# Down projection turned to a transposed output with every unit split into float32r high and low parts, with SBUF regions shared to make room

A Trainium2 kernel in raw Bass, reviewed for correctness before it was run.

## The reference

~~~python
import numpy as np
import jax
import jax.numpy as jnp
def _softmax(x, axis=-1):
    return jax.nn.softmax(x, axis=axis)
def _gelu(x):
    return jax.nn.gelu(x, approximate=True)
def _silu(x):
    return jax.nn.silu(x)
def _sigmoid(x):
    return jax.nn.sigmoid(x)
def _layernorm(x, axis=-1, eps=1e-05):
    m = jnp.mean(x, axis=axis, keepdims=True)
    v = jnp.var(x, axis=axis, keepdims=True)
    return (x - m) / jnp.sqrt(v + eps)
def _scatter_add(tgt, idx, src, axis=0):
    return tgt.at[idx].add(src)
def _segment_sum(src, seg, n):
    return jax.ops.segment_sum(src, seg, n)
kernel_name = 'mk_adaln_ffn_d1_seqx_r8_c01dde'
def setup_inputs(seed: int=0):
    np.random.seed(seed)
    _w = jnp.asarray
    def _rec_inputs():
        import jax
        import jax.numpy as jnp
        _rk = jax.random.key(seed)
        x = -7.109e-05 + 0.9999 * jax.random.normal(jax.random.fold_in(_rk, 1), (32, 32, 256), jnp.float32)
        _lenS = 32 - jax.random.randint(jax.random.fold_in(_rk, 7), (32,), 0, max(1, 32 // 4) + 1, jnp.int32)
        _lenS2 = 32 - jax.random.randint(jax.random.fold_in(_rk, 8), (32,), 0, max(1, 32 // 4) + 1, jnp.int32)
        itok_B_1_198 = jax.random.randint(jax.random.fold_in(_rk, 11), (32,), 1, 199, jnp.int32)
        return (x, itok_B_1_198)
    x, itok_B_1_198 = _rec_inputs()
    def _L0_cond_setup():
        import jax, jax.numpy as jnp
        import numpy as np
        B, C, T = (128, 32, 256)
        S, D = (200, 32)
        key = jax.random.key(seed)
        k1, k2, k3 = jax.random.split(key, 3)
        x = jax.random.normal(k1, (B, C, T), dtype=jnp.float32)
        conditions = jax.random.randint(k2, (B,), 0, S, dtype=jnp.int64)
        weights = jax.random.normal(k3, (S, C, D), dtype=jnp.float32) / jnp.sqrt(jnp.float32(C))
        return {'x': x, 'conditions': conditions, 'weights': weights}
    _L0_cond_all = _L0_cond_setup()
    _L0_cond_in = {k: v for k, v in _L0_cond_all.items() if k in ('weights',)}
    del _L0_cond_all
    def _L0_ffn_setup():
        import jax, jax.numpy as jnp
        import numpy as np
        def _sparsify_2to4(h):
            B, S, I = h.shape
            g = h.reshape(B, S, I // 4, 4)
            a = jnp.abs(g)
            _, idx = jax.lax.top_k(a, 2)
            pos = jnp.arange(4)
            mask = (pos == idx[..., 0:1]) | (pos == idx[..., 1:2])
            return (g * mask.astype(g.dtype)).reshape(B, S, I)
        key = jax.random.key(seed)
        k1, k2, k3, k4 = jax.random.split(key, 4)
        B, S, H, I = (4, 256, 256, 1024)
        x = jax.random.normal(k1, (B, S, H), dtype=jnp.float32)
        w_gate = jax.random.normal(k2, (H, I), dtype=jnp.float32) / np.sqrt(H)
        w_up = jax.random.normal(k3, (H, I), dtype=jnp.float32) / np.sqrt(H)
        w_down = jax.random.normal(k4, (I, H), dtype=jnp.float32) / np.sqrt(I)
        return {'x': x, 'w_gate': w_gate, 'w_up': w_up, 'w_down': w_down}
    _L0_ffn_all = _L0_ffn_setup()
    _L0_ffn_in = {k: v for k, v in _L0_ffn_all.items() if k in ('w_gate', 'w_up', 'w_down')}
    del _L0_ffn_all
    return {'x': x, 'itok_B_1_198': itok_B_1_198, 'L0_cond_weights': _L0_cond_in['weights'], 'L0_ffn_w_gate': _L0_ffn_in['w_gate'], 'L0_ffn_w_up': _L0_ffn_in['w_up'], 'L0_ffn_w_down': _L0_ffn_in['w_down']}
def reference(x, itok_B_1_198, L0_cond_weights, L0_ffn_w_gate, L0_ffn_w_up, L0_ffn_w_down):
    import jax
    import jax.numpy as jnp
    def _L0_cond_ref(x, conditions, weights):
        import jax, jax.numpy as jnp
        import numpy as np
        B, C, T = (128, 32, 256)
        S, D = (200, 32)
        w = weights[conditions]
        return jnp.einsum('bct,bcd->bdt', x, w)
    def _L0_ffn_ref(x, w_gate, w_up, w_down):
        import jax, jax.numpy as jnp
        import numpy as np
        def _sparsify_2to4(h):
            B, S, I = h.shape
            g = h.reshape(B, S, I // 4, 4)
            a = jnp.abs(g)
            _, idx = jax.lax.top_k(a, 2)
            pos = jnp.arange(4)
            mask = (pos == idx[..., 0:1]) | (pos == idx[..., 1:2])
            return (g * mask.astype(g.dtype)).reshape(B, S, I)
        h = jax.nn.silu(jnp.einsum('bsh,hi->bsi', x, w_gate)) * jnp.einsum('bsh,hi->bsi', x, w_up)
        h_sparse = _sparsify_2to4(h)
        return jnp.einsum('bsi,ih->bsh', h_sparse, w_down)
    x = x + _L0_ffn_ref(_L0_cond_ref(x, itok_B_1_198, L0_cond_weights), L0_ffn_w_gate, L0_ffn_w_up, L0_ffn_w_down)
    return x
_drawn_inputs = setup_inputs
def setup_inputs(seed=0):
    import zlib
    import numpy as np
    out = dict(_drawn_inputs(seed))
    spreads = {}
    factors = {}
    for name, (base, spread) in spreads.items():
        noise = np.random.default_rng([zlib.crc32(name.encode()), seed]).standard_normal(out[name].shape)
        drawn = base * np.exp(spread * noise) if base else spread * noise
        out[name] = jnp.asarray(drawn.astype(out[name].dtype))
    for name, factor in factors.items():
        out[name] = (out[name] * factor).astype(out[name].dtype)
    return out
~~~

## The kernel before

This version passed the check below.

~~~python
import concourse.bass as bass
from concourse import mybir
from contextlib import ExitStack
NQ = 2
M = 4
CHUNKS = 4
def adaln_ffn(nc: bass.Bass, x: bass.AP, cond: bass.AP, table: bass.AP, w_gate: bass.AP,
              w_up: bass.AP, w_down: bass.AP, out: bass.AP):
    f32 = mybir.dt.float32
    f32r = mybir.dt.float32r
    bf16 = mybir.dt.bfloat16
    ALU = mybir.AluOpType
    ACT = mybir.ActivationFunctionType
    P = 128
    i32 = mybir.dt.int32
    B, C, T = x.shape
    D = C
    D8 = D // CHUNKS
    NB = P // C
    NG = B // NB
    KT = T // P
    NH = 2
    TH = B * D // NH
    GH = NG // NH
    UNITS = [(half, q) for half in range(NH) for q in range(NQ)]
    PAIRS = len(UNITS) * M
    RING = 3
    WARM_START = 15
    LAST = len(UNITS) - 1
    SPLIT = [0, 2]
    assert UNITS == [(0, 0), (0, 1), (1, 0), (1, 1)]
    DOWN_AFTER = {10: [(0, 0)], 12: [(1, 0)], 15: [(0, 1), (1, 1)]}
    HI, LO = 0, 1
    x_v = x.rearrange("(g b) c t -> (b c) g t", b=NB)
    out_v = out.rearrange("(g b) c t -> (b c) g t", b=NB)
    ctx = ExitStack()
    with ctx:
        def sb(name, shape, dt):
            return ctx.enter_context(nc.sbuf_tensor(name, shape, dt))
        def sem(name):
            return ctx.enter_context(nc.semaphore(name))
        x_sb = sb("x_sb", [P, NG, T], f32)
        cond_sb = sb("cond_sb", [P, 2], i32)
        rows_sb = sb("rows_sb", [P, 1], i32)
        raw_w = [sb("gate_raw", [P, NQ, KT, M * P], f32), sb("up_raw", [P, NQ, KT, M * P], f32)]
        down_raw = sb("down_raw", [P, NQ, M * T], f32)
        w_hl = [sb("gate_hl", [P, 2, NQ, KT, M, P], f32r), sb("up_hl", [P, 2, NQ, KT, M, P], f32r)]
        down_hl = sb("down_hl", [P, 2, M * T], f32r)
        h_hl = sb("h_hl", [P, len(SPLIT), 2, M, TH], f32r)
        y_hl = sb("y_hl", [P, 2, NH, KT, TH], f32r)
        warm = sb("warm", [P, TH], bf16)
        silu = sb("silu", [P, 3, TH], f32)
        h = sb("h", [P, len(UNITS), M, TH], f32)
        a = sb("a", [P, 2, M, TH], f32)
        mix_row = h[:, 1, 0, 0:D8 * C]
        mix_w = h[:, 1, 1, 0:NG * D]
        mix_diag = a[:, 1, 0:2].rearrange("p m t -> p (m t)").rearrange(
            "p (g b d) -> p g b d", g=NG, b=NB)
        far = sb("far", [P, 4, TH], bf16)
        near = sb("near", [P, 2, TH], bf16)
        sums = sb("sums", [P, M, TH], bf16)
        count = sb("count", [P, M, TH], bf16)
        ring = [ctx.enter_context(nc.psum_tensor(f"bank{i}", [P, TH], f32)) for i in range(2 * RING)]
        y_banks = ctx.enter_context(nc.psum_tensor("y_banks", [P, KT, TH], f32))
        cond_in = sem("cond_in")
        x_in = [sem(f"x_in{i}") for i in range(NH)]
        w_in = [[sem(f"gate_in{q}") for q in range(NQ)], [sem(f"up_in{q}") for q in range(NQ)]]
        first_in = sem("first_in")
        down_in = sem("down_in")
        gather_sent = sem("gather_sent")
        mix_in = sem("mix_in")
        rows_done = sem("rows_done")
        zero_done = sem("zero_done")
        transposed = sem("transposed")
        diag_done = sem("diag_done")
        diag_last_done = sem("diag_last_done")
        mixed = sem("mixed")
        y_hi = sem("y_hi")
        y_lo = sem("y_lo")
        w_hi = sem("w_hi")
        w_lo = sem("w_lo")
        pair_done = sem("pair_done")
        silu_done = sem("silu_done")
        h_done = sem("h_done")
        abs_done = sem("abs_done")
        chain = sem("chain")
        masked = sem("masked")
        down_done = sem("down_done")
        out_done = sem("out_done")
        down_hi = sem("down_hi")
        down_lo = sem("down_lo")
        h_hi = sem("h_hi")
        h_lo = sem("h_lo")
        warm_zero = sem("warm_zero")
        table_loaded = sem("table_loaded")
        stored = sem("stored")
        block = ctx.enter_context(nc.Block())
        def gate_bank(n):
            return ring[2 * (n % RING)]
        def up_bank(n):
            return ring[2 * (n % RING) + 1]
        def down_bank(g):
            return y_banks[:, g, 0:T] if g < 2 else ring[2 * ((PAIRS - RING + g // 2 - 1) % RING) + g % 2][:, 0:T]
        Y_PIECES = [(0, k, k + 1) for k in range(KT)] + [(1, 0, KT)]
        def diagonal_block(b, half):
            groups = slice(half * GH, (half + 1) * GH)
            return (mix_diag[b * C:(b + 1) * C, groups, b, :],
                    mix_w[b * C:(b + 1) * C].rearrange("c (g d) -> c g d", d=D)[:, groups, :])
        DVE_BLOCKS = NB - 1
        PIECES = [(0, w, k, k + 1) for w in range(2) for k in range(KT)] + \
                 [(q, w, 0, KT) for q in range(1, NQ) for w in range(2)]
        def pieces_until(q, w, k):
            return 1 + max(i for i, piece in enumerate(PIECES) if piece[:2] == (q, w) and piece[2] <= k)
        def raw_piece(q, w, k, end):
            return raw_w[w][:, q, k:end].rearrange("p k (j g) -> p k j g", j=M)
        @block.sync
        def _(sp):
            sp.dma_start(cond_sb[:], cond).then_inc(cond_in, 16)
            sp.wait_ge(gather_sent, 1)
            sp.dma_start(raw_w[1][:, 0], w_up[:, 0]).then_inc(w_in[1][0], 16)
            sp.dma_start(raw_w[0][:, 1], w_gate[:, 1]).then_inc(w_in[0][1], 16)
            sp.dma_start(raw_w[1][:, 1], w_up[:, 1]).then_inc(w_in[1][1], 16)
            sp.dma_start(x_sb[:, GH:NG, :], x_v[:, GH:NG, :]).then_inc(x_in[1], 16)
            sp.dma_start(down_raw[:], w_down).then_inc(down_in, 16)
            for g in range(NG):
                sp.wait_ge(out_done, g + 1)
                sp.dma_start(out_v[:, g, :], x_sb[:, g, :]).then_inc(stored, 16)
            sp.wait_ge(stored, 16 * NG)
        @block.gpsimd
        def _(pool):
            nc.gpsimd.memset(warm[:], 0.0).then_inc(warm_zero, 1)
            nc.gpsimd.memset(mix_diag, 0.0).then_inc(zero_done, 1)
            pool.wait_ge(cond_in, 16)
            nc.gpsimd.tensor_tensor(rows_sb[:], cond_sb[:, 0:1], cond_sb[:, 1:2], ALU.add).then_inc(rows_done, 1)
            pool.wait_ge(rows_done, 1)
            nc.gpsimd.indirect_dma_start(
                out=mix_row, out_offset=None, in_=table,
                in_offset=bass.IndirectOffsetOnAxis(ap=rows_sb[:], axis=0),
                engine_sem=gather_sent,
            ).then_inc(mix_in, 16)
        @block.scalar
        def _(act):
            act.dma_start(x_sb[:, 0:GH, :], x_v[:, 0:GH, :]).then_inc(x_in[0], 16)
            act.dma_start(raw_w[0][:, 0, 0], w_gate[:, 0, 0]).then_inc(first_in, 16)
            act.wait_ge(gather_sent, 1)
            act.dma_start(raw_w[0][:, 0, 1:], w_gate[:, 0, 1:]).then_inc(w_in[0][0], 16)
            def high_weights(q, w, k, end):
                act.wait_ge(first_in if (q, w, k) == (0, 0, 0) else w_in[w][q], 16)
                nc.scalar.activation(w_hl[w][:, HI, q, k:end], raw_piece(q, w, k, end), ACT.Copy).then_inc(w_hi, 1)
            def high_y(half, k, end):
                act.wait_ge(mixed, KT * half + end)
                nc.scalar.activation(y_hl[:, HI, half, k:end], y_banks[:, k:end], ACT.Copy).then_inc(y_hi, 1)
            def diagonal(half):
                act.wait_ge(transposed, 1)
                act.wait_ge(zero_done, 1)
                nc.scalar.activation(*diagonal_block(NB - 1, half), ACT.Copy).then_inc(diag_last_done, 1)
            def gate_silu(n):
                act.wait_ge(pair_done, n + 1)
                if n >= 3:
                    act.wait_ge(h_done, n - 2)
                nc.scalar.activation(silu[:, n % 3], gate_bank(n)[:], ACT.Silu).then_inc(silu_done, 1)
            def absolute(n):
                u, j = divmod(n, M)
                act.wait_ge(h_done, n + 1)
                if j == 0 and u >= 2:
                    act.wait_ge(masked, M * (u - 1))
                nc.scalar.activation(a[:, u % 2, j], h[:, u, j], ACT.Abs).then_inc(abs_done, 1)
            def high_down():
                act.wait_ge(down_in, 16)
                nc.scalar.activation(down_hl[:, HI], down_raw[:, 0], ACT.Copy).then_inc(down_hi, 1)
            def high_h(u, j):
                act.wait_ge(masked, M * u + j + 2)
                nc.scalar.activation(h_hl[:, SPLIT.index(u), HI, j:j + 2], h[:, u, j:j + 2],
                                     ACT.Copy).then_inc(h_hi, 1)
            act.wait_ge(warm_zero, 1)
            nc.scalar.activation(silu[:, 0, 0:2], warm[:, 0:2], ACT.Silu).then_inc(table_loaded, 1)
            high_weights(*PIECES[0])
            diagonal(0)
            for piece in PIECES[1:KT]:
                high_weights(*piece)
            for piece in Y_PIECES[:KT]:
                high_y(*piece)
            diagonal(1)
            for piece in PIECES[KT:]:
                high_weights(*piece)
            act.wait_ge(table_loaded, 1)
            for n in range(PAIRS):
                u, j = divmod(n, M)
                gate_silu(n)
                if u == 0:
                    absolute(n)
                elif j >= 1:
                    absolute(n - 1)
                if n == 1:
                    high_y(*Y_PIECES[KT])
                    high_down()
                if u == 1 and j == 2:
                    high_h(0, 0)
                elif u == 1 and j == 3:
                    high_h(0, 2)
                elif u == LAST and j == 3:
                    high_h(LAST - 1, 0)
                if u > 0 and j == M - 1:
                    absolute(n)
            high_h(LAST - 1, 2)
        @block.vector
        def _(dve):
            steps = [0]
            def step(instruction):
                steps[0] += 1
                instruction.then_inc(chain, 1)
            def settle():
                dve.wait_ge(chain, steps[0])
            def transpose_rows():
                dve.wait_ge(mix_in, 16)
                nc.vector.transpose(mix_w.rearrange("p (r e) -> p e r", e=D8),
                                    mix_row.rearrange("p (e c) -> p e c", e=D8)).then_inc(transposed, 1)
            def diagonal(half):
                dve.wait_ge(transposed, 1)
                dve.wait_ge(zero_done, 1)
                for b in range(DVE_BLOCKS):
                    nc.vector.tensor_copy(*diagonal_block(b, half)).then_inc(diag_done, 1)
            def low_weights(i):
                q, w, k, end = PIECES[i]
                dve.wait_ge(first_in if i == 0 else w_in[w][q], 16)
                dve.wait_ge(w_hi, i + 1)
                nc.vector.tensor_tensor(w_hl[w][:, LO, q, k:end], raw_piece(q, w, k, end),
                                        w_hl[w][:, HI, q, k:end].bitcast(f32), ALU.subtract).then_inc(w_lo, 1)
            def low_y(i):
                half, k, end = Y_PIECES[i]
                dve.wait_ge(mixed, KT * half + end)
                dve.wait_ge(y_hi, i + 1)
                nc.vector.tensor_tensor(y_hl[:, LO, half, k:end], y_banks[:, k:end],
                                        y_hl[:, HI, half, k:end].bitcast(f32), ALU.subtract).then_inc(y_lo, 1)
            def product(n):
                u, j = divmod(n, M)
                dve.wait_ge(silu_done, n + 1)
                nc.vector.tensor_tensor(h[:, u, j], up_bank(n)[:], silu[:, n % 3],
                                        ALU.mult).then_inc(h_done, 1)
            def compare_far(u):
                au = a[:, u % 2]
                dve.wait_ge(abs_done, M * (u + 1))
                settle()
                step(nc.vector.tensor_tensor(far.rearrange("p (i j) t -> p i j t", j=2),
                                             au[:, 0:2].unsqueeze(2).broadcast_to([P, 2, 2, TH]),
                                             au[:, 2:4].unsqueeze(1).broadcast_to([P, 2, 2, TH]), ALU.is_ge))
            def compare_near(u):
                au = a[:, u % 2]
                step(nc.vector.tensor_tensor(near[:], au[:, 0::2], au[:, 1::2], ALU.is_ge))
            def compare_early(j):
                if j == 2:
                    dve.wait_ge(abs_done, j)
                    step(nc.vector.tensor_tensor(near[:, 0], a[:, 0, 0], a[:, 0, 1], ALU.is_ge))
                dve.wait_ge(abs_done, j + 1)
                step(nc.vector.tensor_tensor(far[:, j - 2::2], a[:, 0, 0:2],
                                             a[:, 0, j:j + 1].broadcast_to([P, 2, TH]), ALU.is_ge))
                if j == 3:
                    step(nc.vector.tensor_tensor(near[:, 1], a[:, 0, 2], a[:, 0, 3], ALU.is_ge))
            def sum_up(u):
                settle()
                step(nc.vector.tensor_tensor(sums[:, 0:2], far[:, 0::2], far[:, 1::2], ALU.add))
                step(nc.vector.tensor_tensor(sums[:, 2:4], far[:, 0:2], far[:, 2:4], ALU.add))
            def tally(u):
                settle()
                if u >= 1:
                    dve.wait_ge(masked, M * u)
                step(nc.vector.tensor_tensor(count[:, 0::3], sums[:, 0::3], near[:], ALU.add))
                step(nc.vector.tensor_tensor(count[:, 1:3], sums[:, 1:3], near[:], ALU.subtract))
                settle()
            KEEPS = [(ALU.is_ge, 2.0), (ALU.is_ge, 1.0), (ALU.is_le, 0.0), (ALU.is_le, 1.0)]
            def mask(u, members):
                for j in members:
                    op, bound = KEEPS[j]
                    nc.vector.scalar_tensor_tensor(h[:, u, j], count[:, j], bound, h[:, u, j],
                                                   op, ALU.mult).then_inc(masked, 1)
            def low_down():
                dve.wait_ge(down_hi, 1)
                nc.vector.tensor_tensor(down_hl[:, LO], down_raw[:, 0], down_hl[:, HI].bitcast(f32),
                                        ALU.subtract).then_inc(down_lo, 1)
            def low_h(u, j):
                i = SPLIT.index(u)
                dve.wait_ge(masked, M * u + j + 2)
                dve.wait_ge(h_hi, (M * i + j) // 2 + 1)
                nc.vector.tensor_tensor(h_hl[:, i, LO, j:j + 2], h[:, u, j:j + 2],
                                        h_hl[:, i, HI, j:j + 2].bitcast(f32), ALU.subtract).then_inc(h_lo, 1)
            def output(g):
                dve.wait_ge(down_done, g + 1)
                nc.vector.tensor_tensor(x_sb[:, g, :], down_bank(g), x_sb[:, g, :],
                                        ALU.add).then_inc(out_done, 1)
            transpose_rows()
            diagonal(0)
            for i in range(KT):
                low_weights(i)
            for i in range(KT):
                low_y(i)
            diagonal(1)
            for i in range(KT, len(PIECES)):
                low_weights(i)
            for n in range(PAIRS):
                u, j = divmod(n, M)
                product(n)
                if u == 0:
                    if j == 1:
                        low_y(KT)
                    elif j == 2:
                        low_down()
                        compare_early(2)
                    elif j == 3:
                        compare_early(3)
                elif u == 1:
                    if j == 0:
                        sum_up(0)
                    elif j == 1:
                        tally(0)
                        mask(0, (0, 1))
                    elif j == 2:
                        mask(0, (2, 3))
                    elif j == 3:
                        low_h(0, 0)
                        low_h(0, 2)
                else:
                    if j == 0:
                        compare_far(u - 1)
                    elif j == 1:
                        compare_near(u - 1)
                        sum_up(u - 1)
                    elif j == 2:
                        tally(u - 1)
                        mask(u - 1, (0, 1))
                    elif j == 3:
                        mask(u - 1, (2, 3))
            low_h(LAST - 1, 0)
            compare_far(LAST)
            low_h(LAST - 1, 2)
            compare_near(LAST)
            sum_up(LAST)
            tally(LAST)
            mask(LAST, range(M))
            for g in range(NG):
                output(g)
        @block.tensor
        def _(pe):
            def warm_up(times):
                for _ in range(times):
                    nc.tensor.matmul(ring[0][:], warm[:, 0:P], warm[:], start=True, stop=True)
            def mixing(half):
                pe.wait_ge(x_in[half], 16)
                if half > 0:
                    pe.wait_ge(y_lo, KT * half)
                pe.wait_ge(diag_done, DVE_BLOCKS * (half + 1))
                pe.wait_ge(diag_last_done, half + 1)
                for k in range(KT):
                    for i in range(GH):
                        g = half * GH + i
                        last = nc.tensor.matmul(y_banks[:, k, i * P:(i + 1) * P],
                                                x_sb[:, g, k * P:(k + 1) * P],
                                                mix_diag[:, g].rearrange("p b d -> p (b d)"),
                                                start=True, stop=True)
                    last.then_inc(mixed, 1)
            def split_product(dst, w, q, half, j):
                terms = [(s, m, k) for s, ms in ((HI, (HI, LO)), (LO, (HI,))) for k in range(KT) for m in ms]
                for i, (s, m, k) in enumerate(terms):
                    if half == 0 and j == 0:
                        pe.wait_ge(w_hi if s == HI else w_lo, pieces_until(q, w, k))
                    if q == 0 and j == 0:
                        pe.wait_ge(y_hi if m == HI else y_lo, k + 1 if half == 0 else len(Y_PIECES))
                    last = nc.tensor.matmul(dst, w_hl[w][:, s, q, k, j], y_hl[:, m, half, k],
                                            start=i == 0, stop=i == len(terms) - 1)
                return last
            def first_gates():
                terms = [(s, m, k) for k in range(KT) for s, m in ((HI, HI), (LO, HI), (HI, LO))]
                for i, (s, m, k) in enumerate(terms):
                    pe.wait_ge(w_hi if s == HI else w_lo, pieces_until(0, 0, k))
                    pe.wait_ge(y_hi if m == HI else y_lo, k + 1)
                    for n in (0, 1):
                        nc.tensor.matmul(gate_bank(n)[:], w_hl[0][:, s, 0, k, n], y_hl[:, m, 0, k],
                                         start=i == 0, stop=i == len(terms) - 1)
            def gate_up(n):
                u, j = divmod(n, M)
                half, q = UNITS[u]
                if n >= RING:
                    pe.wait_ge(h_done, n - RING + 1)
                for w, dst in ((0, gate_bank(n)), (1, up_bank(n))):
                    if w == 0 and n < 2:
                        continue
                    last = split_product(dst[:], w, q, half, j)
                last.then_inc(pair_done, 1)
            def down(g, q, members=range(M)):
                half, i = divmod(g, GH)
                u = half * NQ + q
                tokens = slice(i * P, (i + 1) * P)
                if u in SPLIT:
                    pe.wait_ge(h_lo, M // 2 * (SPLIT.index(u) + 1))
                else:
                    pe.wait_ge(masked, M * u + members[-1] + 1)
                for j in members:
                    cols = slice(j * T, (j + 1) * T)
                    first, end = q == 0 and j == 0, q == NQ - 1 and j == M - 1
                    if u in SPLIT:
                        hs = h_hl[:, SPLIT.index(u)]
                        for i_term, (m, s) in enumerate(((HI, HI), (HI, LO), (LO, HI))):
                            last = nc.tensor.matmul(down_bank(g), hs[:, m, j, tokens], down_hl[:, s, cols],
                                                    start=first and i_term == 0, stop=False)
                    else:
                        last = nc.tensor.matmul(down_bank(g), h[:, u, j, tokens], down_raw[:, q, cols],
                                                start=first, stop=end)
                if end:
                    last.then_inc(down_done, 1)
            pe.wait_ge(warm_zero, 1)
            warm_up(WARM_START)
            mixing(0)
            first_gates()
            for n in range(PAIRS):
                if n == 2:
                    mixing(1)
                gate_up(n)
                for g, q in DOWN_AFTER.get(n, []):
                    pe.wait_ge(down_in, 16)
                    pe.wait_ge(down_lo, 1)
                    pe.wait_ge(y_lo, len(Y_PIECES))
                    down(g, q)
            for g in (2, 3):
                pe.wait_ge(h_done, PAIRS - RING + 1)
                for q in range(NQ):
                    down(g, q)
            for g in range(GH, NG):
                pe.wait_ge(h_done, PAIRS - RING + g // 2)
                down(g, 0)
            for members in ((0,), (1,)):
                for g in range(GH, NG):
                    down(g, NQ - 1, members)
            for g in range(GH, NG):
                down(g, NQ - 1, (2, 3))
def kernel(**inputs):
    import numpy as _np
    import concourse.bacc as _bacc
    from concourse import mybir as _mybir
    from concourse.bass_utils import run_bass_kernel_spmd as _run
    P = 128
    x = _np.asarray(inputs["x"])
    B, C, T = x.shape
    table = _np.asarray(inputs["L0_cond_weights"])
    S, _, D = table.shape
    table = table.reshape(S, C, CHUNKS, D // CHUNKS).transpose(2, 0, 3, 1).reshape(CHUNKS * S, -1)
    NB = P // C
    cond = _np.asarray(inputs["itok_B_1_198"]).reshape(B // NB, NB).T
    cond = _np.broadcast_to(cond[:, :, None], (NB, B // NB, CHUNKS))
    first = _np.broadcast_to(_np.arange(CHUNKS, dtype=cond.dtype) * S, cond.shape)
    cond = _np.stack([cond.reshape(-1), first.reshape(-1)], axis=1)
    def columns(w):
        w = _np.asarray(w).reshape(T // P, P, NQ, P, M)
        return w.transpose(1, 2, 0, 4, 3).reshape(P, NQ, T // P, M * P)
    down = _np.asarray(inputs["L0_ffn_w_down"]).reshape(NQ, P, M * T).transpose(1, 0, 2)
    sent = {
        "x": x,
        "cond": cond,
        "table": table,
        "w_gate": columns(inputs["L0_ffn_w_gate"]),
        "w_up": columns(inputs["L0_ffn_w_up"]),
        "w_down": down,
    }
    nc = _bacc.Bacc("TRN2", target_bir_lowering=False, num_devices=1)
    arrays, args = {}, []
    for name, array in sent.items():
        array = _np.ascontiguousarray(array)
        arrays[f"in_{name}"] = array
        args.append(nc.dram_tensor(f"in_{name}", array.shape, _mybir.dt.from_np(array.dtype),
                                   kind="ExternalInput").ap())
    out = nc.dram_tensor("out", x.shape, _mybir.dt.float32, kind="ExternalOutput").ap()
    adaln_ffn(nc, *args, out)
    result = _run(nc, [arrays], core_ids=[0])
    return result.results[0]["out"]
~~~

## The change

The down projection now keeps a 128-column slice of `w_down` stationary and streams 512 tokens, so each result is a full-bank `[128, 512]` tile in transposed layout. All four hidden units use the three-term high/low float32r product, where two of them used plain fp32 before. The residual arrives pre-transposed as `x_t`, is added in place, and leaves as four stores that the host transposes back. To pay for the larger `h_hl` and `down_hl`, `h` shrinks to two slots, odd `a` reuses `x_sb`, the mixing diagonal moves into `h`, and `xt_sb` reuses the gate staging buffer.

~~~diff
--- before.py
+++ after.py
@@ -3,10 +3,10 @@
 from contextlib import ExitStack
 NQ = 2
 M = 4
 CHUNKS = 4
-def adaln_ffn(nc: bass.Bass, x: bass.AP, cond: bass.AP, table: bass.AP, w_gate: bass.AP,
-              w_up: bass.AP, w_down: bass.AP, out: bass.AP):
+def adaln_ffn(nc: bass.Bass, x: bass.AP, x_t: bass.AP, cond: bass.AP, table: bass.AP,
+              w_gate: bass.AP, w_up: bass.AP, w_down: bass.AP, out: bass.AP):
     f32 = mybir.dt.float32
     f32r = mybir.dt.float32r
     bf16 = mybir.dt.bfloat16
     ALU = mybir.AluOpType
@@ -26,14 +26,13 @@
     PAIRS = len(UNITS) * M
     RING = 3
     WARM_START = 15
     LAST = len(UNITS) - 1
-    SPLIT = [0, 2]
     assert UNITS == [(0, 0), (0, 1), (1, 0), (1, 1)]
-    DOWN_AFTER = {10: [(0, 0)], 12: [(1, 0)], 15: [(0, 1), (1, 1)]}
+    DOWN_AFTER = {9: (0, 0, (0, 1)), 10: (0, 1, (0, 1)), 11: (0, 0, (2, 3)), 12: (0, 1, (2, 3))}
+    ACC_PAIR = 13
     HI, LO = 0, 1
     x_v = x.rearrange("(g b) c t -> (b c) g t", b=NB)
-    out_v = out.rearrange("(g b) c t -> (b c) g t", b=NB)
     ctx = ExitStack()
     with ctx:
         def sb(name, shape, dt):
             return ctx.enter_context(nc.sbuf_tensor(name, shape, dt))
@@ -44,18 +43,20 @@
         rows_sb = sb("rows_sb", [P, 1], i32)
         raw_w = [sb("gate_raw", [P, NQ, KT, M * P], f32), sb("up_raw", [P, NQ, KT, M * P], f32)]
         down_raw = sb("down_raw", [P, NQ, M * T], f32)
         w_hl = [sb("gate_hl", [P, 2, NQ, KT, M, P], f32r), sb("up_hl", [P, 2, NQ, KT, M, P], f32r)]
-        down_hl = sb("down_hl", [P, 2, M * T], f32r)
-        h_hl = sb("h_hl", [P, len(SPLIT), 2, M, TH], f32r)
+        down_hl = sb("down_hl", [P, 2, NQ, M, T], f32r)
+        h_hl = sb("h_hl", [P, len(UNITS), 2, M, TH], f32r)
         y_hl = sb("y_hl", [P, 2, NH, KT, TH], f32r)
         warm = sb("warm", [P, TH], bf16)
         silu = sb("silu", [P, 3, TH], f32)
-        h = sb("h", [P, len(UNITS), M, TH], f32)
-        a = sb("a", [P, 2, M, TH], f32)
+        h = sb("h", [P, 2, M, TH], f32)
+        a_even = sb("a_even", [P, M, TH], f32)
+        a = [a_even[:], x_sb.rearrange("p g t -> p (g t)").rearrange("p (j t) -> p j t", j=M)]
+        xt_sb = raw_w[0].rearrange("p q k n -> p (q k n)").rearrange("p (k t) -> p k t", k=KT)
         mix_row = h[:, 1, 0, 0:D8 * C]
         mix_w = h[:, 1, 1, 0:NG * D]
-        mix_diag = a[:, 1, 0:2].rearrange("p m t -> p (m t)").rearrange(
+        mix_diag = h[:, 1, 2:4].rearrange("p m t -> p (m t)").rearrange(
             "p (g b d) -> p g b d", g=NG, b=NB)
         far = sb("far", [P, 4, TH], bf16)
         near = sb("near", [P, 2, TH], bf16)
         sums = sb("sums", [P, M, TH], bf16)
@@ -92,16 +93,17 @@
         h_hi = sem("h_hi")
         h_lo = sem("h_lo")
         warm_zero = sem("warm_zero")
         table_loaded = sem("table_loaded")
+        xt_in = sem("xt_in")
         stored = sem("stored")
         block = ctx.enter_context(nc.Block())
         def gate_bank(n):
             return ring[2 * (n % RING)]
         def up_bank(n):
             return ring[2 * (n % RING) + 1]
-        def down_bank(g):
-            return y_banks[:, g, 0:T] if g < 2 else ring[2 * ((PAIRS - RING + g // 2 - 1) % RING) + g % 2][:, 0:T]
+        def down_bank(half, k):
+            return y_banks[:, k] if half == 0 else (gate_bank(ACC_PAIR), up_bank(ACC_PAIR))[k][:]
         Y_PIECES = [(0, k, k + 1) for k in range(KT)] + [(1, 0, KT)]
         def diagonal_block(b, half):
             groups = slice(half * GH, (half + 1) * GH)
             return (mix_diag[b * C:(b + 1) * C, groups, b, :],
@@ -110,8 +112,13 @@
         PIECES = [(0, w, k, k + 1) for w in range(2) for k in range(KT)] + \
                  [(q, w, 0, KT) for q in range(1, NQ) for w in range(2)]
         def pieces_until(q, w, k):
             return 1 + max(i for i, piece in enumerate(PIECES) if piece[:2] == (q, w) and piece[2] <= k)
+        GATE_PIECES_END = PIECES.index((1, 0, 0, KT)) + 1
+        OUTPUTS = [(half, k) for half in range(NH) for k in range(KT)]
+        PARTS = [[(0, 2), (2, 4)]] * LAST + [[(j, j + 1) for j in range(M)]]
+        def parts_until(u, j):
+            return sum(len(p) for p in PARTS[:u]) + 1 + max(i for i, p in enumerate(PARTS[u]) if p[0] <= j)
         def raw_piece(q, w, k, end):
             return raw_w[w][:, q, k:end].rearrange("p k (j g) -> p k j g", j=M)
         @block.sync
         def _(sp):
@@ -121,12 +128,16 @@
             sp.dma_start(raw_w[0][:, 1], w_gate[:, 1]).then_inc(w_in[0][1], 16)
             sp.dma_start(raw_w[1][:, 1], w_up[:, 1]).then_inc(w_in[1][1], 16)
             sp.dma_start(x_sb[:, GH:NG, :], x_v[:, GH:NG, :]).then_inc(x_in[1], 16)
             sp.dma_start(down_raw[:], w_down).then_inc(down_in, 16)
-            for g in range(NG):
-                sp.wait_ge(out_done, g + 1)
-                sp.dma_start(out_v[:, g, :], x_sb[:, g, :]).then_inc(stored, 16)
-            sp.wait_ge(stored, 16 * NG)
+            sp.wait_ge(w_hi, GATE_PIECES_END)
+            sp.wait_ge(w_lo, GATE_PIECES_END)
+            sp.dma_start(xt_sb, x_t).then_inc(xt_in, 16)
+            for i, (half, k) in enumerate(OUTPUTS):
+                cols = slice(half * TH, (half + 1) * TH)
+                sp.wait_ge(out_done, i + 1)
+                sp.dma_start(out[:, k, cols], xt_sb[:, k, cols]).then_inc(stored, 16)
+            sp.wait_ge(stored, 16 * len(OUTPUTS))
         @block.gpsimd
         def _(pool):
             nc.gpsimd.memset(warm[:], 0.0).then_inc(warm_zero, 1)
             nc.gpsimd.memset(mix_diag, 0.0).then_inc(zero_done, 1)
@@ -163,16 +174,16 @@
                 u, j = divmod(n, M)
                 act.wait_ge(h_done, n + 1)
                 if j == 0 and u >= 2:
                     act.wait_ge(masked, M * (u - 1))
-                nc.scalar.activation(a[:, u % 2, j], h[:, u, j], ACT.Abs).then_inc(abs_done, 1)
-            def high_down():
+                nc.scalar.activation(a[u % 2][:, j], h[:, u % 2, j], ACT.Abs).then_inc(abs_done, 1)
+            def high_down(q):
                 act.wait_ge(down_in, 16)
-                nc.scalar.activation(down_hl[:, HI], down_raw[:, 0], ACT.Copy).then_inc(down_hi, 1)
-            def high_h(u, j):
-                act.wait_ge(masked, M * u + j + 2)
-                nc.scalar.activation(h_hl[:, SPLIT.index(u), HI, j:j + 2], h[:, u, j:j + 2],
-                                     ACT.Copy).then_inc(h_hi, 1)
+                nc.scalar.activation(down_hl[:, HI, q].rearrange("p j t -> p (j t)"), down_raw[:, q],
+                                     ACT.Copy).then_inc(down_hi, 1)
+            def high_h(u, j, end):
+                act.wait_ge(masked, M * u + end)
+                nc.scalar.activation(h_hl[:, u, HI, j:end], h[:, u % 2, j:end], ACT.Copy).then_inc(h_hi, 1)
             act.wait_ge(warm_zero, 1)
             nc.scalar.activation(silu[:, 0, 0:2], warm[:, 0:2], ACT.Silu).then_inc(table_loaded, 1)
             high_weights(*PIECES[0])
             diagonal(0)
@@ -192,18 +203,21 @@
                 elif j >= 1:
                     absolute(n - 1)
                 if n == 1:
                     high_y(*Y_PIECES[KT])
-                    high_down()
-                if u == 1 and j == 2:
-                    high_h(0, 0)
-                elif u == 1 and j == 3:
-                    high_h(0, 2)
-                elif u == LAST and j == 3:
-                    high_h(LAST - 1, 0)
+                    high_down(0)
+                elif n == 6:
+                    high_h(0, 0, 2)
+                elif n == 7:
+                    high_h(0, 2, 4)
+                    high_down(1)
                 if u > 0 and j == M - 1:
                     absolute(n)
-            high_h(LAST - 1, 2)
+                    if u >= 2:
+                        high_h(u - 1, 0, 2)
+                        high_h(u - 1, 2, 4)
+            for j, end in PARTS[LAST]:
+                high_h(LAST, j, end)
         @block.vector
         def _(dve):
             steps = [0]
             def step(instruction):
@@ -234,29 +248,31 @@
                                         y_hl[:, HI, half, k:end].bitcast(f32), ALU.subtract).then_inc(y_lo, 1)
             def product(n):
                 u, j = divmod(n, M)
                 dve.wait_ge(silu_done, n + 1)
-                nc.vector.tensor_tensor(h[:, u, j], up_bank(n)[:], silu[:, n % 3],
+                if u >= 2:
+                    dve.wait_ge(h_lo, parts_until(u - 2, j))
+                nc.vector.tensor_tensor(h[:, u % 2, j], up_bank(n)[:], silu[:, n % 3],
                                         ALU.mult).then_inc(h_done, 1)
             def compare_far(u):
-                au = a[:, u % 2]
+                au = a[u % 2]
                 dve.wait_ge(abs_done, M * (u + 1))
                 settle()
                 step(nc.vector.tensor_tensor(far.rearrange("p (i j) t -> p i j t", j=2),
                                              au[:, 0:2].unsqueeze(2).broadcast_to([P, 2, 2, TH]),
                                              au[:, 2:4].unsqueeze(1).broadcast_to([P, 2, 2, TH]), ALU.is_ge))
             def compare_near(u):
-                au = a[:, u % 2]
+                au = a[u % 2]
                 step(nc.vector.tensor_tensor(near[:], au[:, 0::2], au[:, 1::2], ALU.is_ge))
             def compare_early(j):
                 if j == 2:
                     dve.wait_ge(abs_done, j)
-                    step(nc.vector.tensor_tensor(near[:, 0], a[:, 0, 0], a[:, 0, 1], ALU.is_ge))
+                    step(nc.vector.tensor_tensor(near[:, 0], a[0][:, 0], a[0][:, 1], ALU.is_ge))
                 dve.wait_ge(abs_done, j + 1)
-                step(nc.vector.tensor_tensor(far[:, j - 2::2], a[:, 0, 0:2],
-                                             a[:, 0, j:j + 1].broadcast_to([P, 2, TH]), ALU.is_ge))
+                step(nc.vector.tensor_tensor(far[:, j - 2::2], a[0][:, 0:2],
+                                             a[0][:, j:j + 1].broadcast_to([P, 2, TH]), ALU.is_ge))
                 if j == 3:
-                    step(nc.vector.tensor_tensor(near[:, 1], a[:, 0, 2], a[:, 0, 3], ALU.is_ge))
+                    step(nc.vector.tensor_tensor(near[:, 1], a[0][:, 2], a[0][:, 3], ALU.is_ge))
             def sum_up(u):
                 settle()
                 step(nc.vector.tensor_tensor(sums[:, 0:2], far[:, 0::2], far[:, 1::2], ALU.add))
                 step(nc.vector.tensor_tensor(sums[:, 2:4], far[:, 0:2], far[:, 2:4], ALU.add))
@@ -270,23 +286,26 @@
             KEEPS = [(ALU.is_ge, 2.0), (ALU.is_ge, 1.0), (ALU.is_le, 0.0), (ALU.is_le, 1.0)]
             def mask(u, members):
                 for j in members:
                     op, bound = KEEPS[j]
-                    nc.vector.scalar_tensor_tensor(h[:, u, j], count[:, j], bound, h[:, u, j],
+                    nc.vector.scalar_tensor_tensor(h[:, u % 2, j], count[:, j], bound, h[:, u % 2, j],
                                                    op, ALU.mult).then_inc(masked, 1)
-            def low_down():
-                dve.wait_ge(down_hi, 1)
-                nc.vector.tensor_tensor(down_hl[:, LO], down_raw[:, 0], down_hl[:, HI].bitcast(f32),
+            def low_down(q):
+                dve.wait_ge(down_hi, q + 1)
+                nc.vector.tensor_tensor(down_hl[:, LO, q].rearrange("p j t -> p (j t)"), down_raw[:, q],
+                                        down_hl[:, HI, q].rearrange("p j t -> p (j t)").bitcast(f32),
                                         ALU.subtract).then_inc(down_lo, 1)
-            def low_h(u, j):
-                i = SPLIT.index(u)
-                dve.wait_ge(masked, M * u + j + 2)
-                dve.wait_ge(h_hi, (M * i + j) // 2 + 1)
-                nc.vector.tensor_tensor(h_hl[:, i, LO, j:j + 2], h[:, u, j:j + 2],
-                                        h_hl[:, i, HI, j:j + 2].bitcast(f32), ALU.subtract).then_inc(h_lo, 1)
-            def output(g):
-                dve.wait_ge(down_done, g + 1)
-                nc.vector.tensor_tensor(x_sb[:, g, :], down_bank(g), x_sb[:, g, :],
+            def low_h(u, j, end):
+                dve.wait_ge(masked, M * u + end)
+                dve.wait_ge(h_hi, parts_until(u, j))
+                nc.vector.tensor_tensor(h_hl[:, u, LO, j:end], h[:, u % 2, j:end],
+                                        h_hl[:, u, HI, j:end].bitcast(f32), ALU.subtract).then_inc(h_lo, 1)
+            def output(i):
+                half, k = OUTPUTS[i]
+                cols = slice(half * TH, (half + 1) * TH)
+                dve.wait_ge(xt_in, 16)
+                dve.wait_ge(down_done, i + 1)
+                nc.vector.tensor_tensor(xt_sb[:, k, cols], down_bank(half, k), xt_sb[:, k, cols],
                                         ALU.add).then_inc(out_done, 1)
             transpose_rows()
             diagonal(0)
             for i in range(KT):
@@ -302,9 +321,9 @@
                 if u == 0:
                     if j == 1:
                         low_y(KT)
                     elif j == 2:
-                        low_down()
+                        low_down(0)
                         compare_early(2)
                     elif j == 3:
                         compare_early(3)
                 elif u == 1:
@@ -314,11 +333,12 @@
                         tally(0)
                         mask(0, (0, 1))
                     elif j == 2:
                         mask(0, (2, 3))
+                        low_h(0, 0, 2)
                     elif j == 3:
-                        low_h(0, 0)
-                        low_h(0, 2)
+                        low_h(0, 2, 4)
+                        low_down(1)
                 else:
                     if j == 0:
                         compare_far(u - 1)
                     elif j == 1:
@@ -328,17 +348,23 @@
                         tally(u - 1)
                         mask(u - 1, (0, 1))
                     elif j == 3:
                         mask(u - 1, (2, 3))
-            low_h(LAST - 1, 0)
+                        low_h(u - 1, 0, 2)
+                        low_h(u - 1, 2, 4)
             compare_far(LAST)
-            low_h(LAST - 1, 2)
             compare_near(LAST)
             sum_up(LAST)
             tally(LAST)
-            mask(LAST, range(M))
-            for g in range(NG):
-                output(g)
+            mask(LAST, (0, 1))
+            low_h(LAST, 0, 1)
+            mask(LAST, (2,))
+            low_h(LAST, 1, 2)
+            mask(LAST, (3,))
+            low_h(LAST, 2, 3)
+            low_h(LAST, 3, 4)
+            for i in range(len(OUTPUTS)):
+                output(i)
         @block.tensor
         def _(pe):
             def warm_up(times):
                 for _ in range(times):
@@ -384,28 +410,20 @@
                     if w == 0 and n < 2:
                         continue
                     last = split_product(dst[:], w, q, half, j)
                 last.then_inc(pair_done, 1)
-            def down(g, q, members=range(M)):
-                half, i = divmod(g, GH)
-                u = half * NQ + q
-                tokens = slice(i * P, (i + 1) * P)
-                if u in SPLIT:
-                    pe.wait_ge(h_lo, M // 2 * (SPLIT.index(u) + 1))
-                else:
-                    pe.wait_ge(masked, M * u + members[-1] + 1)
+            def down(u, k, members=range(M)):
+                half, q = UNITS[u]
+                pe.wait_ge(down_hi, q + 1)
+                pe.wait_ge(down_lo, q + 1)
                 for j in members:
-                    cols = slice(j * T, (j + 1) * T)
-                    first, end = q == 0 and j == 0, q == NQ - 1 and j == M - 1
-                    if u in SPLIT:
-                        hs = h_hl[:, SPLIT.index(u)]
-                        for i_term, (m, s) in enumerate(((HI, HI), (HI, LO), (LO, HI))):
-                            last = nc.tensor.matmul(down_bank(g), hs[:, m, j, tokens], down_hl[:, s, cols],
-                                                    start=first and i_term == 0, stop=False)
-                    else:
-                        last = nc.tensor.matmul(down_bank(g), h[:, u, j, tokens], down_raw[:, q, cols],
-                                                start=first, stop=end)
-                if end:
+                    for m, s in ((HI, HI), (HI, LO), (LO, HI)):
+                        pe.wait_ge(h_hi if m == HI else h_lo, parts_until(u, j))
+                        last = nc.tensor.matmul(down_bank(half, k), down_hl[:, s, q, j, k * P:(k + 1) * P],
+                                                h_hl[:, u, m, j],
+                                                start=(q, j, m, s) == (0, 0, HI, HI),
+                                                stop=(q, j, m, s) == (NQ - 1, M - 1, LO, HI))
+                if q == NQ - 1 and members[-1] == M - 1:
                     last.then_inc(down_done, 1)
             pe.wait_ge(warm_zero, 1)
             warm_up(WARM_START)
             mixing(0)
@@ -413,25 +431,19 @@
             for n in range(PAIRS):
                 if n == 2:
                     mixing(1)
                 gate_up(n)
-                for g, q in DOWN_AFTER.get(n, []):
-                    pe.wait_ge(down_in, 16)
-                    pe.wait_ge(down_lo, 1)
+                if n in DOWN_AFTER:
                     pe.wait_ge(y_lo, len(Y_PIECES))
-                    down(g, q)
-            for g in (2, 3):
-                pe.wait_ge(h_done, PAIRS - RING + 1)
-                for q in range(NQ):
-                    down(g, q)
-            for g in range(GH, NG):
-                pe.wait_ge(h_done, PAIRS - RING + g // 2)
-                down(g, 0)
-            for members in ((0,), (1,)):
-                for g in range(GH, NG):
-                    down(g, NQ - 1, members)
-            for g in range(GH, NG):
-                down(g, NQ - 1, (2, 3))
+                    down(*DOWN_AFTER[n])
+            for k in range(KT):
+                down(1, k)
+            pe.wait_ge(h_done, ACC_PAIR + 1)
+            for k in range(KT):
+                down(2, k)
+            for j in range(M):
+                for k in range(KT):
+                    down(LAST, k, (j,))
 def kernel(**inputs):
     import numpy as _np
     import concourse.bacc as _bacc
     from concourse import mybir as _mybir
@@ -452,8 +464,9 @@
         return w.transpose(1, 2, 0, 4, 3).reshape(P, NQ, T // P, M * P)
     down = _np.asarray(inputs["L0_ffn_w_down"]).reshape(NQ, P, M * T).transpose(1, 0, 2)
     sent = {
         "x": x,
+        "x_t": x.reshape(B * C, T // P, P).transpose(2, 1, 0),
         "cond": cond,
         "table": table,
         "w_gate": columns(inputs["L0_ffn_w_gate"]),
         "w_up": columns(inputs["L0_ffn_w_up"]),
@@ -465,8 +478,8 @@
         array = _np.ascontiguousarray(array)
         arrays[f"in_{name}"] = array
         args.append(nc.dram_tensor(f"in_{name}", array.shape, _mybir.dt.from_np(array.dtype),
                                    kind="ExternalInput").ap())
-    out = nc.dram_tensor("out", x.shape, _mybir.dt.float32, kind="ExternalOutput").ap()
+    out = nc.dram_tensor("out", (P, T // P, B * D), _mybir.dt.float32, kind="ExternalOutput").ap()
     adaln_ffn(nc, *args, out)
     result = _run(nc, [arrays], core_ids=[0])
-    return result.results[0]["out"]
+    return result.results[0]["out"].transpose(2, 1, 0).reshape(B, D, T)
~~~

## The check

The check is the build for the chip, then a run in the instruction-level simulator with its race detector on. The run must end, and the outputs must be finite and agree with the reference within bounds. The ways it can end:

A. it passes
B. a data race: two accesses to the same memory (SBUF, PSUM or DRAM) that nothing orders, a PSUM bank conflict among them
C. a semaphore race: a wait that different increments can meet, or an increment or clear that is not ordered with a wait and can change what the wait sees
D. deadlock or hang: instructions wait on each other for ever, whether the build finds the cycle, the simulator stops, or the run times out
E. NaN or inf turns up in an output or on the way
F. wrong values: finite, but they differ from the reference by more than the check allows
G. a read of memory that was never written or still holds another tile's data, or an access out of bounds
H. the build refuses the kernel: no space, an operand or instruction that the hardware rules do not allow, or a check of the builder such as low-precision accumulation
I. the chip stops the program with an error

## The review, before the run

Sizes: TH=512, KT=2, M=4, four units, 16 pairs.

**SBUF space.** Per partition in KiB: `x_sb` 8, `raw_w` 16, `down_raw` 8, `w_hl` 32, `down_hl` 16, `h_hl` 64, `y_hl` 16, `warm` 1, `silu` 6, `h` 16, `a_even` 8, and 14 for the bf16 tiles. That makes 205 plus a few bytes. The Trainium skill's "SBUF — State Buffer" page gives about 208 usable, so it fits with little room. PSUM is 6 + 2 banks, as before.

**`a[1]` over `x_sb`.** PE reads `x_sb` in `mixing(1)`. ACT first overwrites it in `absolute(4)`. Before that, ACT ran `high_y(*Y_PIECES[KT])` at n=1, which waits `mixed` >= 4. Safe. `x_sb` has no later reader in its old role.

**`mix_diag` in `h[:, 1, 2:4]`.** First overwritten by `product(6)`. DVE already passed `low_y(KT)`, which waits `mixed` >= 4. `mix_row` and `mix_w` keep their places and ordering.

**`xt_sb` over `raw_w[0]`.** `GATE_PIECES_END` is 5. Gate pieces are 0, 1 and 4, so `w_hi` >= 5 and `w_lo` >= 5 cover both readers. Those readers waited for the three gate DMAs, which orders the overwrite. `output` waits `xt_in`.

**Two slots of `h`.** `parts_until` gives 1,1,2,2 / 3,3,4,4 / 5,5,6,6 / 7..10. `product(8)` needs `h_lo` >= 1, produced by DVE at n=6. `product(10)` needs 2, from n=7. `product(12)` and `product(14)` need 3 and 4, both from n=11. All precede the wait in DVE order. `low_h` waits `h_hi`, so ACT's read is covered too. The order of `high_h` calls on ACT (n=6, 7, 11, 11, 15, 15, tail) matches that of `low_h`.

**Deadlock.**
- At n=6 DVE waits `h_hi` >= 1. ACT needs `h_done` >= 6 and `masked` >= 2, both from DVE n=5.
- At n=11 ACT needs `h_done` >= 12 and `masked` >= 8. DVE issues `product(11)` and `mask(1, (2, 3))` before waiting in `low_h`.
- n=15 has the same shape.
- In the tail, `low_h(3, j)` follows the mask that raises `masked` to 13+j.
- PE's first down after pair 9 needs `h_lo` >= 1 from DVE n=6. The one after pair 11 needs 2, from n=7.
- `down_hi`/`down_lo` reach 2 at n=7, before `down(1, k)`.

**PSUM.** Half 0 accumulates in `y_banks`, after `y_lo` >= 3, which also implies ACT's last read. Half 1 takes `ring[2]` and `ring[3]` (13 % 3 = 1). `h_done` >= 14 means ACT and DVE have read pair 13, and pairs 14 and 15 use other banks. Each `(half, k)` group owns a whole bank. `start` fires only at `(0, 0, HI, HI)`, and `stop` at the last term. The "PSUM — Partial Sum Buffer" skill page says the clear covers one bank, so interleaved groups do not disturb each other. `down_done` counts 1, 2 for u=1 and 3, 4 for u=3, matching `OUTPUTS`. When `output` on DVE reads one bank, PE writes only other banks.

**Indices.** The hidden row is q·512 + p·4 + j in both `columns` and `w_down`. `lhsT` is `[hidden, 128 columns]` and `rhs` is `[hidden, 512 tokens]`. Tokens run (batch, d), as do the last axis of `x_t` and the host's `transpose(2, 1, 0).reshape(B, D, T)`. `sent` order matches the signature. No use of `SPLIT` or `out_v` remains.

**Stores.** Four DMAs raise `stored` to 64, the value awaited at the end.

**Uninitialised reads.** Each `h_hl` and `down_hl` slice is waited on separately before PE reads it. `absolute(4..7)` fills `a[1]` before `compare_far(1)`.

**Numerics.** The top-2 choice uses unchanged arithmetic. Units 1 and 3 adopt the three-term product already accepted for units 0 and 2.

Least trust: the shared regions together with the 205 KiB total. Their hazards close through cross-engine chains rather than direct waits in a few places, but the earlier version relied on the same kind of chain.

Chances: A 89%, B 4%, C 1%, D 1%, E 0.5%, F 1.5%, G 0.5%, H 2%, I 0.5%.
Forecast: A.

## The result

The version passed the check. It also gave the right result on a Trainium2 chip.

## An earlier try

An earlier version of this change failed with a data race:

~~~text
RaceCondition: Single-core race (core 0)
WRITE(h) without proper synchronization with prior op READ(h) which is DVE instruction #55, but this WRITE is only synchronized with DVE instructions through #54.
Prior Instruction I-328 : DVE TensorTensor wait:S[h_hi]>=3 out=[dt.float32r@h_hl_set+6144:[[16384, 128], [1, 1024]]] in=[dt.float32@h_set+2048:[[4096, 128], [1, 1024]], dt.float32@h_hl_set+4096:[[16384, 128], [1, 1024]]] op=AluOpType.subtract  update:S[h_lo]++1
Current Instruction I-333 : DVE TensorTensor wait:S[silu_done]>=13 out=[dt.float32@h_set+2048:[[4096, 128], [1, 512]]] in=[dt.float32@bank1_set:[[512, 128], [1, 512]], dt.float32@silu_set:[[1536, 128], [1, 512]]] op=AluOpType.mult  update:S[h_done]++1
~~~

From that version to this one:

~~~diff
--- before.py
+++ after.py
@@ -249,6 +249,8 @@
             def product(n):
                 u, j = divmod(n, M)
                 dve.wait_ge(silu_done, n + 1)
+                if u >= 2:
+                    dve.wait_ge(h_lo, parts_until(u - 2, j))
                 nc.vector.tensor_tensor(h[:, u % 2, j], up_bank(n)[:], silu[:, n % 3],
                                         ALU.mult).then_inc(h_done, 1)
             def compare_far(u):
~~~

## Why

**Two slots of `h`, the place an earlier try decides.** `product(n)` for `u >= 2` overwrites a slot that `low_h(u - 2, ...)` read on the same engine. What orders them directly is `dve.wait_ge(h_lo, parts_until(u - 2, j))`. The earlier try lacked only that guard and failed with a race.

The report can be counted out:
- The writer waits `S[silu_done]>=13`, so it is `product(12)`, writing slot 1, j=0 (`h_set+2048`).
- The reader waits `S[h_hi]>=3` and writes `h_hl_set+6144`. That is unit 1 (4096) plus LO (2048), so `low_h(1, 0, 2)`.
- Counting DVE data instructions from `transpose_rows()`, the second mask of n=11 is #54 and `low_h(1, 0, 2)` is #55.

Without the guard, the routes to `product(12)` stop at #54. Before `gate_silu(12)`, ACT ran `high_h(1, 2, 4)`, which waits `masked` >= 8, and DVE's own wait on `masked` in `low_h(1, 2, 4)` has the same target. That increment comes from #54, one instruction short of the reader. PE relays nothing later: its last wait on `h_lo` before pair 12 is for 2. With the guard, `parts_until(1, 0)` is 3, and the third `h_lo` increment is #55 itself.

Unit 2's products were covered by a longer route. ACT's `absolute(7)` waits `h_done` >= 8 before `gate_silu(8)`, and `product(7)` follows `low_h(0, 0, 2)`. `product(10)` is likewise behind `absolute(8)`. That cover depended on where `low_h` stood in the loop. By the same trace `product(13)` also lacked cover; that was not run.

**`a[1]` over `x_sb`.** PE's last read of `x_sb` raises `mixed` to 4. ACT waits for that in `high_y(*Y_PIECES[KT])` at n=1, before `absolute(4)` writes. DVE gives a second cover: `absolute(4)` waits `h_done` >= 5, and `product(4)` follows `low_y(KT)`, which also waits `mixed` >= 4.

**`mix_diag` in `h[:, 1, 2:4]`.** `product(6)` overwrites it after DVE passed `low_y(KT)`, which waits `mixed` >= 4. Placing it in j=0 or 1 of that slot would have overlapped `mix_row` or `mix_w`. Not run.

**`xt_sb` over `raw_w[0]`.** SP waits `w_hi` and `w_lo` at `GATE_PIECES_END`, which is 5. The last gate piece has index 4, so a target of 4 would let the DMA land before both engines had read it. Not run.

**Accumulators.** Half 1 uses `ring[2]` and `ring[3]`, since 13 % 3 is 1. `pe.wait_ge(h_done, ACC_PAIR + 1)` means pair 13 has been read, and pairs 14 and 15 use other banks. Each group has a bank to itself, so the single `start` at `(0, 0, HI, HI)` clears no other group.

**Numbers.** Each term waits for its own `h_hi` or `h_lo` part, and `down_hi` and `down_lo` are awaited per `q`. Hidden rows agree between `columns` and `w_down`, and the token order of `x_t` matches the host's final transpose.

**Not settled.** Only the `h_lo` guard is shown by a run to be needed, and it was absent for all trips together. No run shows which other waits are redundant, or whether the unguarded version would give wrong values.

## On a chip

This version also gave the right result on a Trainium2 chip, so its pass does not rest on the simulator alone, though no other timing or input is shown. Whether the unguarded write after read would go wrong on a chip is not run: the skill page "VectorE: DVE Perf Modes" reports stale same-engine reads after writes, which is the opposite order of accesses.

## The review in hindsight

The forecast was right. The deciding step for the riskiest place was "`product(12)` and `product(14)` need 3 and 4, both from n=11. All precede the wait in DVE order." Those counts show that the wait names the last reader of each half slot and that it can be met.

There is one gap at that step, though its counts are right. The review checked that wait as a matter of counts and deadlock, and never asked what the ordering would be without it. Tracing `silu_done` >= 13 back through ACT would have shown a chain that ends at the second mask of n=11, one instruction before `low_h(1, 0, 2)`. DVE's own wait on `masked` in `low_h(1, 2, 4)` ends at the same mask. That marks the guard as essential.

Instead it gave least trust to "the shared regions together with the 205 KiB total". The shown failure was in the two-slot `h`, where reader and writer are on the same engine. Its remark that the hazards close through cross-engine chains in a few places was fair, but for `product(12)` such a chain did not reach far enough and a direct wait closes it.

## What to carry to other kernels

When a buffer loses slots, list the last reader of each slot on every engine that reads it, and check that the next writer is ordered behind each compute reader's own increment or that of a later compute instruction on the reader's engine, or behind an explicit drain of that engine, even when both run on one engine. A chain through other engines covers only up to the increment it carries, and here it stopped one instruction short. Work this out for every trip: in this kernel without the guard, one unit's reuse was covered by chance of placement and part of the next unit's was not.
